# A change to a kernel

A Trainium2 kernel in Tile for eight cores. Each change is traced through the code before it is run; then its result is given, and at the end why.

## The reference

~~~python
import numpy as np
import jax
import jax.numpy as jnp
def _softmax(x, axis=-1):
    return jax.nn.softmax(x, axis=axis)
def _gelu(x):
    return jax.nn.gelu(x, approximate=True)
def _silu(x):
    return jax.nn.silu(x)
def _sigmoid(x):
    return jax.nn.sigmoid(x)
def _layernorm(x, axis=-1, eps=1e-5):
    m = jnp.mean(x, axis=axis, keepdims=True)
    v = jnp.var(x, axis=axis, keepdims=True)
    return (x - m) / jnp.sqrt(v + eps)
def _scatter_add(tgt, idx, src, axis=0):
    return tgt.at[idx].add(src)
def _segment_sum(src, seg, n):
    return jax.ops.segment_sum(src, seg, n)
kernel_name = 'mk_conv_preact_d1_conv_nchw256_e9570a'
def setup_float32(seed: int = 0):
    np.random.seed(seed)
    _w = jnp.asarray
    def _rec_inputs():
        import jax
        import jax.numpy as jnp
        _gk = jax.random.key(0)
        x = -7.109e-05 + 0.9999 * jax.random.normal(jax.random.fold_in(_gk, 1), (16, 256, 128, 128), jnp.float32)
        return x
    x = _rec_inputs()
    def _L0_conv_setup():
        import jax, jax.numpy as jnp
        import numpy as np
        POS_IDX = np.array([0, 2, 4, 10, 14, 20, 22, 24])
        NEG_IDX = np.array([6, 7, 8, 11, 13, 16, 17, 18])
        def _build_rpdc_kernel(weight):
            C = weight.shape[0]
            w = weight.reshape(C, 1, 9)
            tap = w[:, :, 1:]
            buf = jnp.zeros((C, 1, 25), dtype=weight.dtype)
            buf = buf.at[:, :, POS_IDX].set(tap)
            buf = buf.at[:, :, NEG_IDX].set(-tap)
            return buf.reshape(C, 1, 5, 5)
        key = jax.random.key(0)
        kx, kw = jax.random.split(key)
        x = jax.random.normal(kx, (16, 256, 128, 128), dtype=jnp.float32)
        weight = jax.random.normal(kw, (256, 1, 3, 3), dtype=jnp.float32) * 0.1
        return {'x': x, 'weight': weight}
    _L0_conv_all = _L0_conv_setup()
    _L0_conv_in = {k: v for k, v in _L0_conv_all.items() if k in ('weight', )}
    del _L0_conv_all
    return {
        "x": x,
        "L0_conv_weight": _L0_conv_in["weight"],
    }
def reference_float32(x, L0_conv_weight):
    import jax
    import jax.numpy as jnp
    def _L0_conv_ref(x, weight):
        import jax, jax.numpy as jnp
        import numpy as np
        POS_IDX = np.array([0, 2, 4, 10, 14, 20, 22, 24])
        NEG_IDX = np.array([6, 7, 8, 11, 13, 16, 17, 18])
        def _build_rpdc_kernel(weight):
            C = weight.shape[0]
            w = weight.reshape(C, 1, 9)
            tap = w[:, :, 1:]
            buf = jnp.zeros((C, 1, 25), dtype=weight.dtype)
            buf = buf.at[:, :, POS_IDX].set(tap)
            buf = buf.at[:, :, NEG_IDX].set(-tap)
            return buf.reshape(C, 1, 5, 5)
        C = weight.shape[0]
        kernel = _build_rpdc_kernel(weight)
        return jax.lax.conv_general_dilated(x, kernel, window_strides=(1, 1), padding=[(2, 2), (2, 2)], rhs_dilation=(1, 1), dimension_numbers=('NCHW', 'OIHW', 'NCHW'), feature_group_count=C)
    def _gn(v, G=32, eps=1e-5):
        B_, C_, H_, W_ = v.shape
        g = v.reshape(B_, G, C_ // G, H_, W_)
        m = jnp.mean(g, axis=(2, 3, 4), keepdims=True)
        s = jnp.var(g, axis=(2, 3, 4), keepdims=True)
        return ((g - m) / jnp.sqrt(s + eps)).reshape(v.shape)
    def _ln_c(v, eps=1e-6):
        m = jnp.mean(v, axis=1, keepdims=True)
        s = jnp.var(v, axis=1, keepdims=True)
        return (v - m) / jnp.sqrt(s + eps)
    def _ln_t(v, eps=1e-5):
        m = jnp.mean(v, axis=-1, keepdims=True)
        s = jnp.var(v, axis=-1, keepdims=True)
        return (v - m) / jnp.sqrt(s + eps)
    def _to_tokens(v):
        B_, C_, H_, W_ = v.shape
        return v.reshape(B_, C_, H_ * W_).transpose(0, 2, 1)
    def _from_tokens(t, like):
        B_, C_, H_, W_ = like.shape
        return t.transpose(0, 2, 1).reshape(B_, C_, H_, W_)
    x = x + _L0_conv_ref(_gn(x), L0_conv_weight)
    return x
_drawn_inputs = setup_float32
def setup_float32(seed=0):
    import zlib
    import numpy as np
    out = dict(_drawn_inputs(seed))
    spreads = {}
    factors = {}
    for name, (base, spread) in spreads.items():
        noise = np.random.default_rng([zlib.crc32(name.encode()), seed]).standard_normal(out[name].shape)
        drawn = base * np.exp(spread * noise) if base else spread * noise
        out[name] = jnp.asarray(drawn.astype(out[name].dtype))
    for name, factor in factors.items():
        out[name] = (out[name] * factor).astype(out[name].dtype)
    return out
def setup_inputs():
    return {k: jnp.asarray(v).astype(jnp.bfloat16) for k, v in setup_float32(0).items()}
def reference(**inputs):
    out = reference_float32(**{k: v.astype(jnp.float32) for k, v in inputs.items()})
    return jax.tree.map(lambda v: v.astype(jnp.bfloat16), out)
~~~

## The kernel

This version passes the check below.

~~~python
import ml_dtypes
import numpy as np
import concourse.bass as bass
from concourse import mybir
from concourse.libnrt import ArmIdentity, get_dma_mask_from_physical, logical_to_physical_core_id
BF16 = mybir.dt.bfloat16
F32 = mybir.dt.float32
ALU = mybir.AluOpType
ACTF = mybir.ActivationFunctionType
N_CORES = 8
PHASES = 4
EXTRA0 = 29
OWN0 = 28
RANKS = ((4, 1, 5), (2, 6, 3, 7), (7,))
FIRST = (4, 0)
DEPTH = (5, 3, 2)
NX = 6
OWN = 6
IMAGE_STEPS = 2
EARLY = 4
NM = 11
PITCH = 66
BAND = NM * PITCH
SLOTS = [
    (None, None, 0, (4, 6, 1)),
    (None, None, 3, (5,)),
    (1, 0, 1, (6, 1)),
    (1, 0, 2, (7, 2)),
    (1, 0, 3, (8, 3)),
    (None, None, 2, (2, 7)),
    (0, 1, 1, (1, 6)),
    (0, 1, 2, (2, 7)),
    (0, 1, 3, (3, 8)),
    (None, None, 1, (4,)),
    (None, None, 4, (5, 8, 3)),
]
POS_IDX = [0, 2, 4, 10, 14, 20, 22, 24]
NEG_IDX = [6, 7, 8, 11, 13, 16, 17, 18]
TERM = {(1, i // 5 - 2, i % 5): t + 1 for t, i in enumerate(POS_IDX)}
TERM.update({(-1, i // 5 - 2, i % 5): t + 1 for t, i in enumerate(NEG_IDX)})
def _band_runs():
    left = set()
    for m, (ain, aout, dxi, taps) in enumerate(SLOTS):
        for t in taps:
            hits = [(sg, s) for s in (0, -1, 1) for sg in (1, -1)
                    if TERM.get((sg, 2 * s + (0 if ain is None else ain - aout), dxi)) == t]
            assert len(hits) == 1
            left.add((hits[0][0], m * PITCH + 1 - hits[0][1], t))
    assert len(left) == 22
    runs = []
    while left:
        best = None
        for a in sorted(left):
            for b in sorted(left):
                if b[0] == a[0] and b[1] > a[1] and b[2] > a[2]:
                    run, dc, dt = [a, b], b[1] - a[1], b[2] - a[2]
                    while (a[0], run[-1][1] + dc, run[-1][2] + dt) in left:
                        run.append((a[0], run[-1][1] + dc, run[-1][2] + dt))
                    if best is None or len(run) > len(best):
                        best = run
        best = best or [min(left)]
        two = len(best) > 1
        runs.append((best[0][0], best[0][1], best[1][1] - best[0][1] if two else 1,
                     best[0][2], best[1][2] - best[0][2] if two else 1, len(best)))
        left -= set(best)
    return runs
def input_shard_spec():
    return {}
def _credit_signals(ranks):
    table = [()] * 128
    for base in range(0, 128, 8):
        core = [logical_to_physical_core_id(base + r) for r in range(8)]
        table[core[0]] = tuple((core[r], r + 3 if r < 5 else r + 7) for r in ranks)
    return tuple(table)
CREDITS = tuple(_credit_signals(sorted(ranks)) for ranks in RANKS)
def _identity():
    return np.tile(np.eye(64, dtype=np.float32), (2, 1)).astype(ml_dtypes.bfloat16)
def kernel(tc, ins, outs):
    nc = tc.nc
    x, wt, out = ins["x"], ins["L0_conv_weight"], outs[0]
    xv = x.rearrange("b (g q c) (h a) w -> g b (c h) q (a w)", q=4, c=2, a=2)
    ov = out.rearrange("b c (h a) w -> b h c (a w)", a=2)
    from contextlib import ExitStack
    with ExitStack() as es:
        pool = lambda name, bufs, **kw: es.enter_context(tc.tile_pool(name=name, bufs=bufs, **kw))
        const = pool("const", 1)
        rpool = pool("recv", 1)
        wpool = pool("wpool", 2)
        wxpool = pool("wxpool", 1)
        xpool = pool("xpool", 1)
        npool = pool("npool", 1)
        spool = pool("spool", 3)
        small = pool("small", 4)
        dpool = pool("dpool", PHASES, space=bass.MemoryType.DRAM)
        pconv = pool("pconv", 3, space=bass.MemoryType.PSUM)
        pstat = pool("pstat", 1, space=bass.MemoryType.PSUM)
        wrev = const.tile([128, 4 * BAND], BF16, name="wrev")
        ident_d = nc.inline_tensor(_identity(), name="identity")
        ident = const.tile([128, 64], BF16, name="ident")
        wraw = const.tile([2, 32, 4, 9], BF16, name="wraw")
        def group_index(eng):
            pid = eng.partition_id()
            idx = (2 * pid + 3) % 7
            return pid, idx, idx + (OWN0 - 3) * (pid == 0)
        nc.scalar.dma_start(out=wraw[:].rearrange("c g q t -> c (g q) t"), in_=wt.rearrange("(j c) o kh kw -> c j (o kh kw)", c=2))
        nc.scalar.dma_start(out=ident[:], in_=ident_d[:, :])
        psp, isp, g0sp = group_index(nc.sync)
        eps = const.tile([128, 1], F32, name="eps")
        nc.vector.memset(eps[:], 1e-5)
        ones = const.tile([128, 128], F32, name="ones")
        nc.vector.memset(ones[:], 1.0 / 128.0)
        zeros = const.tile([128, 512], BF16, name="zeros")
        nc.vector.memset(zeros[:], 0.0)
        bands = [const.tile([2, 62 + 4 * BAND + 2], BF16, name=f"band{i}") for i in range(2)]
        nc.vector.memset(bands[0][:], 0.0)
        pdv, idv, g0dv = group_index(nc.vector)
        recv = [[rpool.tile([128, len(RANKS[t]), 2048], BF16, name=f"recv{t}_{d}") for d in range(DEPTH[t])] for t in range(len(RANKS))]
        xbuf = [xpool.tile([128, 2, 4, 256], BF16, name=f"xt{i}") for i in range(NX)]
        xn = []
        for i in range(2):
            t = npool.tile([128, 4, 2, 2, 132], BF16, name=f"xn{i}")
            nc.gpsimd.memset(t[:, :, :, :, 0:2], 0.0)
            nc.gpsimd.memset(t[:, :, :, :, 130:132], 0.0)
            xn.append(t)
        steps = []
        for ph in range(PHASES):
            for i in range(8):
                steps.append((ph, i))
                if ph and i % 3 == 1 and sum(j == PHASES for j, _ in steps) < 8:
                    steps.append((PHASES, sum(j == PHASES for j, _ in steps)))
        assert len(steps) == 40 and all(j == 0 for j, _ in steps[:8])
        def load(k, images=(0, 1), when=None):
            j, i = steps[k]
            xt = xbuf[k % NX]
            for b in images:
                if j == PHASES:
                    src, cond = xv[bass.ds(isp + (EXTRA0 - FIRST[0]), 1), 2 * i + b], has_extra
                elif j == 0:
                    src, cond = xv[bass.ds(g0sp, 1), 2 * i + b], when
                else:
                    src, cond = xv[bass.ds(isp + 7 * j, 1), 2 * i + b], not0
                src = src.rearrange("o p q e -> (o p) q e")
                for q in ((slice(0, 2), slice(2, 4)) if (k, b) == (0, 0) else (slice(0, 4),)):
                    for e in ((slice(0, 256),) if k < NX else (slice(0, 128), slice(128, 256))):
                        nc.sync.dma_start(out=xt[:, b, q, e], in_=src[:, q, e], cond=cond)
        load(0)
        is0 = nc.sync.snap(psp == 0)
        not0 = nc.sync.snap(psp > 0)
        has_extra = nc.sync.snap((psp > 0) * (isp >= OWN0 - EXTRA0 + FIRST[0]))
        warm = const.tile([128, 1], F32, name="warm")
        nc.scalar.activation(out=warm[:], in_=eps[:], func=ACTF.Sqrt)
        runs = _band_runs()
        width = 62 + 4 * BAND + 2
        def fill_band(j, reverse=False):
            g = g0dv if j == 0 else idv + (7 * j if j < PHASES else EXTRA0 - FIRST[0])
            for sg, col, dc, tap, dt, n in runs:
                band = bands[int(reverse)][:]
                at, step = 62 + col, 1
                if reverse:
                    at, step = width - 1 - at, -1
                dst = bass.AP(tensor=band.tensor, offset=band.offset + at,
                              ap=[list(band.ap[0]), [2 * BAND * step, 2], [BAND * step, 2], [dc * step, n]])
                src = wraw[:, bass.ds(g, 1)].rearrange("c g (l p) t -> c p (g l) t", l=2)[:, :, :, tap:tap + (n - 1) * dt + 1:dt]
                nc.vector.tensor_scalar(out=dst, in0=src, scalar1=float(sg), scalar2=None, op0=ALU.mult)
        def weight_tile(j):
            return (wxpool.tile([128, 4, NM, PITCH], BF16, name="wx") if j == PHASES else
                    wpool.tile([128, 4, NM, PITCH], BF16, name="wm"))
        def spread_band(wtile, p):
            n = 2 * BAND
            for c in range(2):
                row = bands[0][c:c + 1, 0:n]
                src = bass.AP(tensor=row.tensor, offset=row.offset + 63 + p * n, ap=[list(row.ap[0]), [-1, 64], [1, n]])
                nc.sync.dma_start(out=wtile[64 * c:64 * c + 64, 2 * p:2 * p + 2].rearrange("p q m e -> p (q m e)"), in_=src)
        def copy_band():
            copy = dpool.tile([2, width], BF16, name="band_copy")
            nc.sync.dma_start(out=copy[:], in_=bands[1][:])
            return copy
        def spread_reversed(copy, cond):
            for c in range(2):
                row = copy[c:c + 1]
                src = bass.AP(tensor=row.tensor, offset=row.offset + 1, ap=[[1, 64], [1, 4 * BAND]])
                nc.sync.dma_start(out=wrev[64 * c:64 * c + 64, :], in_=src, cond=cond)
        def turn_band(wtile, p):
            r = wrev[:]
            src = bass.AP(tensor=r.tensor, offset=r.offset + 4 * BAND - 1 - p * BAND, ap=[list(r.ap[0]), [-1, BAND]])
            nc.vector.tensor_copy(wtile[:, p].rearrange("p m e -> p (m e)"), src)
        bst, mvs, scs = {}, {}, {}
        def stats_half(k, b, h):
            xt = xbuf[k % NX]
            if h == 0:
                bst[k, b] = small.tile([128, 2, 6], F32, name="st")
            nc.vector.bn_stats(out=bst[k, b][:, h, :], in_=xt[:, b, 2 * h:2 * h + 2, :].rearrange("p q e -> p (q e)"))
        def stats_aggregate(k, b):
            if b == 0:
                mvs[k] = small.tile([128, 2, 2], F32, name="mv")
            nc.vector.bn_aggr(out=mvs[k][:, b, :], in_=bst.pop((k, b))[:].rearrange("p h s -> p (h s)"))
        def stats_image(k, b):
            stats_half(k, b, 0)
            stats_half(k, b, 1)
            stats_aggregate(k, b)
        def stats_sum(k):
            mv = mvs[k]
            msq = small.tile([128, 2], F32, name="msq")
            nc.vector.tensor_tensor(out=msq[:], in0=mv[:, :, 0], in1=mv[:, :, 0], op=ALU.mult)
            nc.vector.tensor_tensor(out=mv[:, :, 1], in0=mv[:, :, 1], in1=msq[:], op=ALU.add)
            ps = pstat.tile([128, 2, 2], F32, name="ps_small")
            nc.tensor.matmul(ps[:].rearrange("p b s -> p (b s)"), ones[:], mv[:].rearrange("p b s -> p (b s)"), start=True, stop=True)
            return ps
        def stats_scale(k, ps):
            gs = small.tile([128, 2, 2], F32, name="gs")
            nc.vector.tensor_copy(gs[:].rearrange("p b s -> p (b s)"), ps[:].rearrange("p b s -> p (b s)"))
            sc = scs[k] = small.tile([128, 2, 2], F32, name="sc")
            nc.vector.tensor_tensor(out=sc[:, :, 0], in0=gs[:, :, 0], in1=gs[:, :, 0], op=ALU.mult)
            nc.vector.tensor_tensor(out=sc[:, :, 0], in0=gs[:, :, 1], in1=sc[:, :, 0], op=ALU.subtract)
            nc.scalar.activation(out=sc[:, :, 1], in_=sc[:, :, 0], func=ACTF.Sqrt, bias=eps[:, 0:1], scale=1.0)
            nc.vector.reciprocal(sc[:, :, 0], sc[:, :, 1])
            nc.vector.scalar_tensor_tensor(out=sc[:, :, 1], in0=gs[:, :, 0], scalar=-1.0, in1=sc[:, :, 0], op0=ALU.mult, op1=ALU.mult)
        def image_sum(k, b):
            mv = mvs[k][:, b]
            nc.vector.scalar_tensor_tensor(out=mv[:, 1:2], in0=mv[:, 0:1], scalar=mv[:, 0:1], in1=mv[:, 1:2], op0=ALU.mult, op1=ALU.add)
            ps = pstat.tile([128, 2], F32, name="ps_small")
            nc.tensor.matmul(ps[:], ones[:], mv, start=True, stop=True)
            return ps
        def image_scale(k, b, ps):
            if b == 0:
                scs[k] = small.tile([128, 2, 2], F32, name="sc")
            sc = scs[k][:, b]
            nc.vector.tensor_scalar(out=sc[:, 0:1], in0=ps[:, 0:1], scalar1=ps[:, 0:1], scalar2=ps[:, 1:2], op0=ALU.mult, op1=ALU.subtract)
            nc.scalar.activation(out=sc[:, 1:2], in_=sc[:, 0:1], func=ACTF.Sqrt, bias=eps[:, 0:1], scale=-1.0)
            nc.vector.reciprocal(sc[:, 0:1], sc[:, 1:2])
            nc.vector.tensor_scalar(out=sc[:, 1:2], in0=ps[:, 0:1], scalar1=sc[:, 0:1], scalar2=-1.0, op0=ALU.mult, op1=ALU.mult)
        def normalise(k, images=(0, 1), pieces=(slice(0, 4),)):
            xk, xt, sc = xn[k % 2], xbuf[k % NX], scs[k]
            for b in images:
                for q in pieces:
                    nc.vector.tensor_scalar(out=xk[:, q, b, :, 2:130], in0=xt[:, b, q].rearrange("p q (a w) -> p q a w", a=2),
                                            scalar1=sc[:, b, 0:1], scalar2=sc[:, b, 1:2], op0=ALU.mult, op1=ALU.add)
        def conv_mat(k, m, o, c, q, b, lane):
            P = slice(64 * c, 64 * c + 64)
            if m < 0:
                lhsT, rhs = ident[P, :], xbuf[k % NX][P, b, q, :].rearrange("p (a w) -> p a w", a=2)
            else:
                ain, aout, dxi, _ = SLOTS[m]
                lhsT, xk = weights[steps[k][0]][P, 2 * (q % 2) + q // 2, m, 0:64], xn[k % 2]
                if ain is None:
                    rhs = xk[P, q, b, :, dxi:dxi + 128]
                else:
                    o, rhs = o[:, aout, :], xk[P, q, b, ain, dxi:dxi + 128]
            nc.tensor.matmul(o, lhsT, rhs, start=(m == -1), stop=(m == NM - 1), tile_position=(64 * c, 64 * lane))
        def conv_pair(k, pc, hq):
            for q2 in range(2):
                for m in range(-1, NM):
                    for c in range(2):
                        for b in range(2):
                            conv_mat(k, m, pc[64 * b:64 * b + 64, c, q2], c, 2 * hq + q2, b, b)
        def conv_image(k, pc, hq, b, mats):
            for m in mats:
                for c in range(2):
                    for q2 in range(2):
                        conv_mat(k, m, pc[64 * q2:64 * q2 + 64, c, 0], c, hq + 2 * q2, b, q2)
        def evacuate(stage, hq, pc):
            nc.scalar.activation(out=stage[:, 2 * hq:2 * hq + 2].rearrange("p q c e -> p c q e"),
                                 in_=pc[:].rearrange("p c q a w -> p c q (a w)"), func=ACTF.Identity)
        def evacuate_image(stage, hq, b, pc):
            nc.scalar.activation(out=stage[:, 2 * b + hq], in_=pc[:, :, 0].rearrange("p c a w -> p c (a w)"), func=ACTF.Identity)
        count = [0, 0, 0]
        def back(k, stage):
            j, i = steps[k]
            jobs = []
            for half in ((0, 1) if k < IMAGE_STEPS else (None,)):
                for t in ((0, 2) if j == PHASES else (0, 1)):
                    if t == 2 and i < OWN:
                        continue
                    ranks = RANKS[t]
                    n = count[t] - (half == 1)
                    count[t] = n + 1
                    d = n % DEPTH[t]
                    slot = recv[t][d]
                    inc = None
                    if n >= DEPTH[t] and half != 1:
                        inc = cc.remote_sem_update_broadcast(credit[t][d], signals=CREDITS[t], release=[slot[:]]).ins.remote_sem_inc()
                    jobs.append((half, t, d, slot, inc, ranks, second[t][k] if half == 1 else arrived[t][d]))
            rows = lambda half: slice(0, 128) if half is None else slice(64 * half, 64 * half + 64)
            for arm in tc.SwitchCoreId([mybir.EngineType.Pool], n=128):
                r = arm.logical % 8
                base = arm.logical - r
                p0 = logical_to_physical_core_id(base)
                pa0 = ArmIdentity(p0, n=128).pa
                if k == 0 and r == 0:
                    cc.wait_entry_barrier(synchronizes=[])
                for half, t, d, slot, inc, ranks, sem in jobs:
                    if inc is not None:
                        cc.wait_inc(credit[t][d], inc, block_collective=True)
                    if r == 0:
                        tot = (1 if half is None else 2) * sum(get_dma_mask_from_physical(logical_to_physical_core_id(base + o), p0).bit_count() for o in ranks)
                        cc.wait_inc(sem, tot, acquire=[slot[rows(half)]])
                    elif r in ranks:
                        s, mask = RANKS[t].index(r), get_dma_mask_from_physical(arm.pa.phys, p0)
                        flat = stage[:].rearrange("p q c e -> p (q c e)")
                        if half is None:
                            parts = [(slot[:, s], flat)]
                        else:
                            parts = [(slot[rows(half), s, 1024 * l:1024 * l + 1024], flat[64 * l:64 * l + 64, 1024 * half:1024 * half + 1024])
                                     for l in range(2)]
                        for dst, src in parts:
                            cc.remote_dma(dst, src, remote_sem=sem, pid=pa0.pnc, routing_id=pa0.rid, dma_engine_mask=mask)
            for half, t, d, slot, inc, ranks, sem in jobs:
                g = (EXTRA0, None, OWN0)[t] if j == PHASES else 7 * j + FIRST[t]
                imgs = range(2) if half is None else (half,)
                for b in imgs:
                    o = ov[2 * i + b]
                    if t == 0 and j == 0 and i < OWN and half is None:
                        nc.sync.dma_start(out=o[:, 8 * OWN0:8 * OWN0 + 8, :],
                                          in_=stage[64 * b:64 * b + 64].rearrange("p q c e -> p (q c) e"), cond=is0)
                    elif t == 0 and j == 0 and i < OWN:
                        for l in range(2):
                            nc.sync.dma_start(out=o[:, 8 * OWN0 + 4 * l:8 * OWN0 + 4 * l + 4, :],
                                              in_=stage[64 * l:64 * l + 64, 2 * b:2 * b + 2].rearrange("p q c e -> p (q c) e"), cond=is0)
                for b in imgs:
                    nc.sync.dma_start(out=ov[2 * i + b][:, 8 * g:8 * (g + len(ranks)), :],
                                      in_=slot[64 * b:64 * b + 64].rearrange("p s (c e) -> p (s c) e", c=8), cond=is0)
        cc = es.enter_context(tc.collective(replica_groups=[list(range(8))], shared_outs=[s[:] for ring in recv for s in ring],
                                            sems=2 * (sum(DEPTH) + IMAGE_STEPS) - DEPTH[2]))
        sems = list(cc.sems)
        arrived = [[sems.pop() for _ in range(n)] for n in DEPTH]
        second = [[sems.pop() for _ in range(IMAGE_STEPS)] for _ in range(2)]
        credit = [[sems.pop() for _ in range(n)] for n in DEPTH[:2]]
        def psum():
            return pconv.tile([128, 2, 2, 2, 128], F32, name="pc")
        es.enter_context(tc.manual_schedule())
        idle = pstat.tile([128, 512], F32, name="ps_idle")
        def keep_warm(n):
            for _ in range(n):
                nc.tensor.matmul(idle[:], zeros[:, 0:128], zeros[:], start=True, stop=True)
        halves = (slice(0, 4, 2), slice(1, 4, 2))
        weights = {0: weight_tile(0)}
        keep_warm(10)
        fill_band(0)
        spread_band(weights[0], 0)
        spread_band(weights[0], 1)
        for k in range(1, NX):
            load(k, when=None if k < EARLY else is0)
        nc.gpsimd.memset(bands[1][:], 0.0)
        nc.gpsimd.memset(wrev[:], 0.0)
        units = [(k, b) for k in range(IMAGE_STEPS) for b in range(2)]
        stats_image(0, 0)
        pcs = [psum(), psum()]
        for hq in range(2):
            conv_image(0, pcs[hq], hq, 0, [-1])
        ps = image_sum(0, 0)
        keep_warm(3)
        stats_half(0, 1, 0)
        image_scale(0, 0, ps)
        normalise(0, (0,), halves)
        for n, (k, b) in enumerate(units):
            after = units[n + 1:] + [(IMAGE_STEPS, 0), (IMAGE_STEPS, 1)]
            kn, bn = after[0]
            if b == 0:
                stage = spool.tile([128, 4, 2, 256], BF16, name="stage")
            stats_half(kn, bn, 1)
            stats_aggregate(kn, bn)
            if kn == IMAGE_STEPS:
                stats_image(kn, 1)
            pc = pcs[0] if n == 0 else psum()
            conv_image(k, pc, 0, b, range(0 if n == 0 else -1, NM))
            evacuate_image(stage, 0, b, pc)
            if kn < IMAGE_STEPS:
                ps = image_sum(kn, bn)
                stats_half(*after[1], 0)
                image_scale(kn, bn, ps)
                normalise(kn, (bn,), halves)
            pc = pcs[1] if n == 0 else psum()
            conv_image(k, pc, 1, b, range(0 if n == 0 else -1, NM))
            evacuate_image(stage, 1, b, pc)
            if kn == IMAGE_STEPS:
                ps = stats_sum(kn)
                stats_scale(kn, ps)
                normalise(kn)
            if b == 1:
                back(k, stage)
                load(k + EARLY, when=not0)
        fills = {2: 1, 6: PHASES, 11: 2, 21: 3}
        turns = {4: (1, 0), 5: (1, 1), 6: (1, 2, 3), 9: (PHASES, 0, 1, 2, 3)}
        turns.update({10 * j - 7 + p: (j, p) for j in (2, 3) for p in range(4)})
        for k in range(IMAGE_STEPS, len(steps)):
            stage = spool.tile([128, 4, 2, 256], BF16, name="stage")
            if k + 1 < len(steps):
                stats_image(k + 1, 0)
                stats_image(k + 1, 1)
            pc = psum()
            conv_pair(k, pc, 0)
            evacuate(stage, 0, pc)
            if k + 1 < len(steps):
                ps = stats_sum(k + 1)
                stats_scale(k + 1, ps)
                normalise(k + 1)
            pc = psum()
            conv_pair(k, pc, 1)
            evacuate(stage, 1, pc)
            back(k, stage)
            if k + EARLY < len(steps):
                load(k + EARLY, when=not0)
            if k in turns:
                j, *ps = turns[k]
                if j not in weights:
                    weights[j] = weight_tile(j)
                for p in ps:
                    turn_band(weights[j], p)
            if k - 1 in fills:
                spread_reversed(copy, has_extra if fills[k - 1] == PHASES else not0)
            if k in fills:
                fill_band(fills[k], reverse=True)
                copy = copy_band()
~~~

## The check

Each version is built for the chip and then run in the instruction-level simulator with its race detector on. The run must end, and the outputs must be finite and agree with the reference within bounds. A version can fail by a data race, a semaphore race, a deadlock, NaN or inf, wrong values, a read of memory that it has not written, or a refusal by the build. The simulator fills memory that was never written with NaN and refuses most reads of bytes that still belong to an earlier tile. Tile gives a tile its slot at its first write; tiles of one tag take their slots in the order in which the code first writes them, while other ready work may be reordered; a deadlock over slots is found when the kernel is built.

## Change 1, to the kernel above

~~~diff
--- before.py
+++ after.py
@@ -141,7 +141,7 @@
                     src, cond = xv[bass.ds(isp + 7 * j, 1), 2 * i + b], not0
                 src = src.rearrange("o p q e -> (o p) q e")
                 for q in ((slice(0, 2), slice(2, 4)) if (k, b) == (0, 0) else (slice(0, 4),)):
-                    for e in ((slice(0, 256),) if k < NX else (slice(0, 128), slice(128, 256))):
+                    for e in ((slice(0, 256),) if j == 0 else (slice(0, 128), slice(128, 256))):
                         nc.sync.dma_start(out=xt[:, b, q, e], in_=src[:, q, e], cond=cond)
         load(0)
         is0 = nc.sync.snap(psp == 0)
@@ -175,8 +175,8 @@
             copy = dpool.tile([2, width], BF16, name="band_copy")
             nc.sync.dma_start(out=copy[:], in_=bands[1][:])
             return copy
-        def spread_reversed(copy, cond):
-            for c in range(2):
+        def spread_reversed(copy, cond, cs):
+            for c in cs:
                 row = copy[c:c + 1]
                 src = bass.AP(tensor=row.tensor, offset=row.offset + 1, ap=[[1, 64], [1, 4 * BAND]])
                 nc.sync.dma_start(out=wrev[64 * c:64 * c + 64, :], in_=src, cond=cond)
@@ -292,7 +292,7 @@
                     if inc is not None:
                         cc.wait_inc(credit[t][d], inc, block_collective=True)
                     if r == 0:
-                        tot = (1 if half is None else 2) * sum(get_dma_mask_from_physical(logical_to_physical_core_id(base + o), p0).bit_count() for o in ranks)
+                        tot = (1 if half is None else 4 if (k, half) == (0, 0) else 2) * sum(get_dma_mask_from_physical(logical_to_physical_core_id(base + o), p0).bit_count() for o in ranks)
                         cc.wait_inc(sem, tot, acquire=[slot[rows(half)]])
                     elif r in ranks:
                         s, mask = RANKS[t].index(r), get_dma_mask_from_physical(arm.pa.phys, p0)
@@ -300,8 +300,10 @@
                         if half is None:
                             parts = [(slot[:, s], flat)]
                         else:
-                            parts = [(slot[rows(half), s, 1024 * l:1024 * l + 1024], flat[64 * l:64 * l + 64, 1024 * half:1024 * half + 1024])
-                                     for l in range(2)]
+                            n = 512 if (k, half) == (0, 0) else 1024
+                            parts = [(slot[rows(half), s, 1024 * l + e:1024 * l + e + n],
+                                      flat[64 * l:64 * l + 64, 1024 * half + e:1024 * half + e + n])
+                                     for e in range(0, 1024, n) for l in range(2)]
                         for dst, src in parts:
                             cc.remote_dma(dst, src, remote_sem=sem, pid=pa0.pnc, routing_id=pa0.rid, dma_engine_mask=mask)
             for half, t, d, slot, inc, ranks, sem in jobs:
@@ -364,13 +366,15 @@
             pc = pcs[0] if n == 0 else psum()
             conv_image(k, pc, 0, b, range(0 if n == 0 else -1, NM))
             evacuate_image(stage, 0, b, pc)
+            pc = pcs[1] if n == 0 else psum()
+            first = range(0 if n == 0 else -1, 4)
+            conv_image(k, pc, 1, b, first)
             if kn < IMAGE_STEPS:
                 ps = image_sum(kn, bn)
                 stats_half(*after[1], 0)
                 image_scale(kn, bn, ps)
                 normalise(kn, (bn,), halves)
-            pc = pcs[1] if n == 0 else psum()
-            conv_image(k, pc, 1, b, range(0 if n == 0 else -1, NM))
+            conv_image(k, pc, 1, b, range(first.stop, NM))
             evacuate_image(stage, 1, b, pc)
             if kn == IMAGE_STEPS:
                 ps = stats_sum(kn)
@@ -379,8 +383,8 @@
             if b == 1:
                 back(k, stage)
                 load(k + EARLY, when=not0)
-        fills = {2: 1, 6: PHASES, 11: 2, 21: 3}
-        turns = {4: (1, 0), 5: (1, 1), 6: (1, 2, 3), 9: (PHASES, 0, 1, 2, 3)}
+        fills = {2: 1, 5: PHASES, 11: 2, 21: 3}
+        turns = {5: (1, 0), 6: (1, 1), 7: (1, 2, 3), 9: (PHASES, 0, 1, 2, 3)}
         turns.update({10 * j - 7 + p: (j, p) for j in (2, 3) for p in range(4)})
         for k in range(IMAGE_STEPS, len(steps)):
             stage = spool.tile([128, 4, 2, 256], BF16, name="stage")
@@ -406,8 +410,9 @@
                     weights[j] = weight_tile(j)
                 for p in ps:
                     turn_band(weights[j], p)
-            if k - 1 in fills:
-                spread_reversed(copy, has_extra if fills[k - 1] == PHASES else not0)
+            for c in range(2):
+                if k - 1 - c in fills:
+                    spread_reversed(copy, has_extra if fills[k - 1 - c] == PHASES else not0, (c,))
             if k in fills:
                 fill_band(fills[k], reverse=True)
                 copy = copy_band()
~~~

### Trace

1. The diff, hunk by hunk.
   - `load`: the column split test becomes `j == 0` instead of `k < NX`. It touches `xbuf`.
   - `spread_reversed`: takes `cs`, the halves of `wrev` to write.
   - `tot`: the factor is 4 for (k, half) == (0, 0).
   - `parts`: four remote copies of 512 elements at (0, 0). It touches `recv` slots and the arrival semaphores.
   - Image loop: the second `psum()` and the slots up to 3 move ahead of `image_sum`. It touches `pconv`, `ps_small` and `xn`.
   - `fills` and `turns`: the PHASES fill moves from 6 to 5, and the turns of phase 1 move from 4, 5, 6 to 5, 6, 7.
   - Spread loop: half c is written at step fill + 1 + c. It touches `wrev`, `copy` and `bands[1]`.

2. Load split. The steps with j == 0 are k = 0..7. For k < 6 both tests give one slice. For k = 6 and 7 the new test gives `slice(0, 256)` where two slices of 128 stood. The bytes covered in `xt[:, b, q, e]` are the same, and for k ≥ 8 nothing changes. Values and buffers are unaffected.

3. Remote parts. Does the awaited total match? For k = 0, half = 0, n = 512, e in (0, 512), l in (0, 1): four copies. Destinations are `1024*l + e .. + 512`: 0, 1024, 512, 1536, which cover 2048 columns once. Sources are flat columns e .. e + 512 on rows 64l .. 64l + 64, since 1024 * half is 0. Each copy has 64 rows on both sides. For half = 1, n = 1024 gives e = 0 only and two copies, factor 2. The earlier form paired factor 2 with two copies of the same mask, so 4 pairs with four. The half-0 job waits on `arrived[t][0]` and the half-1 job on `second[t][0]`, so the two cannot fill each other's count. The local name `n` is rebound only after the jobs loop is finished with it. The counts agree.

4. Image loop and PSUM. A `pc` tile is 2·2·2·128·4 = 4096 bytes, two banks; three of them take six, and `ps_small` and `ps_idle` take two, eight in all. Allocation order: pcs[0], pcs[1], then n = 1 takes the third slot for hq 0 and pcs[0]'s slot for hq 1. `evacuate_image(stage, 0, ...)` of n = 0 stands earlier in the ScalarE stream, so the new first write at n = 1 waits on something already issued. No cycle forms.

5. Accumulation groups across the move. For n = 0, `first` is range(0, 4) on pcs[1], whose m = -1 was issued with `start` earlier; the rest is range(4, 11), ending with stop at 10. For n = 1, range(-1, 4) then range(4, 11). The matmul of `image_sum` in between goes to the `ps_small` bank, and the Trainium skill's PSUM page limits the clearing by a group's first matmul to its own bank and quadrants, so the open group in `pc` is kept. Within `pc`, c selects a bank and q2 a 64-partition half, so groups stay apart.

6. Does `normalise(kn, (bn,))`, now between two parts of a convolution, overwrite what the later part reads? At n = 0 it writes xn[0] image 1 while the convolution reads xn[0] image 0. At n = 1 it writes xn[1] image 0 while xn[0] image 1 is read. At n = 2 it writes xn[1] image 1. At n = 3 kn == IMAGE_STEPS and the branch is skipped; `normalise(2)` stands after the convolution. All disjoint.

7. Now the schedule of `wrev`, in code order: within one k, turns come first, then spreads, then a fill.
   - k = 2: fill of phase 1, `copy` made.
   - k = 3: c = 0, k - 1 = 2, rows 0..63 written. c = 1 needs k - 2 = 1, absent.
   - k = 4: c = 1, k - 2 = 2, rows 64..127 written.
   - k = 5: turn (1, 0), whole phase-1 band present. Then fill of PHASES and a new `copy`.
   - k = 6: turn (1, 1), still right. Then c = 0, k - 1 = 5 is in `fills`: `spread_reversed(copy, has_extra, (0,))` overwrites rows 0..63 with the PHASES band.
   - k = 7: turn (1, 2, 3) runs on `wrev`.

8. Does the k = 7 turn still see phase 1 in rows 0..63? `turn_band` reads all 128 partitions of `wrev` for p = 2 and 3. The k = 6 DMA precedes it in program order, so the tracked dependency makes the turn read the new bytes. The condition is `has_extra`: pid > 0 and isp ≥ 28 - 29 + 4 = 3. With isp = (2·pid + 3) % 7, pids 1..7 give 5, 0, 2, 4, 6, 1, 3, so cores 1, 4, 5 and 7 overwrite. There `weights[1][0:64, 2:4]` takes the weights of another group index. Used from k = 8, these give finite but wrong convolutions. No line rewrites `weights[1]` before then.

9. The later fills, by the same order. `turns.update` gives 10·2 - 7 = 13 for (2, 0) and 23 for (3, 0).
   - k = 11: fill of phase 2. k = 12: c = 0 written.
   - k = 13: turn (2, 0) runs first, then c = 1 with k - 2 = 11 is written.
   So at k = 13 rows 64..127 still hold the previous contents: the PHASES band on `has_extra` cores, the phase-1 band on the other nonzero cores. `weights[2][64:128, 0]` is wrong on every core from 1 to 7. The same occurs at k = 23 for phase 3: c = 0 at 22, turn (3, 0) at 23 before c = 1. The middle PHASES case is sound: spreads at 6 and 7, turn at 9, first use at k = 10.

10. Could this surface as something other than wrong values? `wrev` was zeroed by `memset` over all 128 partitions and later overwritten by real bands, so nothing unwritten is read. The turns and spreads are ordinary tile accesses that are ordered as written, so no race follows. `bands[1]` at k = 5 is refilled after the k = 2 copy read it, likewise ordered. `copy` at k = 4 is still the k = 2 one. `dpool` has PHASES = 4 buffers for four copies.

11. Size of the error. Kernel taps are about 0.1 in spread, eight positive and eight negative per channel, on normalised input. Swapping one channel's taps for another's changes the convolution by about its own size, some 0.5 per element, over quarters or more of the affected groups' channels. A rounding bound for bf16 does not absorb that.

12. Weighing. Steps 2 to 6 show no fault in the loads, counts, PSUM or `xn`. Steps 7 to 9 show two certain ordering faults in the band schedule: rows 0..63 replaced before the phase-1 turns end, and rows 64..127 written after the first turns of phases 2 and 3. Both are finite and hold on every schedule. The forecast is that the run ends and its outputs differ from the reference.

Verdict before the run: it gives wrong values (chance of passing: 3 in 100).

### Result

The version gave wrong values.

~~~text
AssertionError: relative error 1.624430e-01 > 2e-2
assert 0.16244295723277583 < 0.02
~~~

## Trying a fix

Steps 7 to 9 found this fault: the 0.162 relative error against the 2e-2 limit fits their finite, wrong weights. Each band's turns must start after both spreads, at fill + 3 or later, and end by the step of the next band's first spread. Moving turns keeps the split and the earlier fill.

~~~diff
--- before.py
+++ after.py
@@ -385,6 +385,6 @@
                 load(k + EARLY, when=not0)
         fills = {2: 1, 5: PHASES, 11: 2, 21: 3}
-        turns = {5: (1, 0), 6: (1, 1), 7: (1, 2, 3), 9: (PHASES, 0, 1, 2, 3)}
-        turns.update({10 * j - 7 + p: (j, p) for j in (2, 3) for p in range(4)})
+        turns = {5: (1, 0, 1), 6: (1, 2, 3), 9: (PHASES, 0, 1, 2, 3)}
+        turns.update({10 * j - 6 + p: (j, p) for j in (2, 3) for p in range(4)})
         for k in range(IMAGE_STEPS, len(steps)):
             stage = spool.tile([128, 4, 2, 256], BF16, name="stage")
~~~

Phase 1 turns at 5 and 6, before the spread at 6 in code order. Phases 2 and 3 spread at 12, 13 and 22, 23, turn at 14 to 17 and 24 to 27, and are first used at 19 and 30. Their slots' earlier weights were last used at 7 and 17. No tile or count is added; only a second fault hidden behind the wrong values remains a small risk. Chance of passing: 94 in 100.

The patched version passed the check.

The pass confirms that the order of turns and spreads was the fault, and the patch cures it; it was not run on a chip. The split spreads and the fill at 5 stay. It gives up the spacing of the first two phase-1 turns, with p = 0 and 1 now both at k = 5, and one of the steps that stood between the later turns and their first use. Fills at 6, 10 and 20 would also order the bands. The run tested no other hunk alone.

## Why change 1 failed

The deciding rule comes from the code and the order in which Tile traces it: a turn needs both halves of its own band in `wrev` and no half of the next. Before the change one step wrote both halves, at fill + 1. With fills at 6, 11 and 21 that was k = 7, 12 and 22, after the phase-1 turns had ended at 6 and before those of phases 2 and 3 began at 13 and 23. A chip would copy the same wrong bytes (not run).

The trace in hindsight. The forecast was right, and by the real cause. Steps 7 to 9 decided it, and their `has_extra` cores 1, 4, 5 and 7 recount correctly.

Step 11 is false in "over quarters or more of the affected groups' channels". Each group has 8 channels. In phase 1, two values of p in one half give 2 of 8, a quarter; in phases 2 and 3, p = 0 in one half gives 1 of 8. Over the cores that is 4·2 + 7·1 + 7·1 = 22 of 256 channels, for which a rough estimate gives a relative error near 0.15, close to the one reported.

The patched version passes with the load, remote-copy and image-loop edits in place, which agrees with steps 2 to 6 in the simulator.

To carry over. When a write of a reused staging buffer is split over two loop steps, list per step the order of reads, half-writes and refills, and check that every reader comes after each half-write of its own data that it reads and before the next write to those bytes.
